# A change to a kernel

A Trainium2 kernel in raw Bass. Each change is traced through the code before it is run; then its result is given, and at the end why.

## The inputs

From the reference program:

~~~python
kernel_name = 'mk_seq_postln_d1_jaxref_r4_8566f2'
~~~

The reference program's inputs, by name, type and shape:

~~~text
L0_attn_q: float32 [4, 2048, 256]
L0_attn_in_proj_weight: float32 [768, 256]
L0_attn_in_proj_bias: float32 [768]
L0_attn_out_w: float32 [256, 256]
L0_attn_out_b: float32 [256]
L0_attn_rel_pe: float32 [129, 16]
L0_ffn_Wr: float32 [8, 256]
L0_ffn_Wqkv: float32 [8, 256, 384]
L0_ffn_Wo: float32 [8, 128, 256]
~~~

## The kernel

This version passes the check below. Parts that the changes do not touch are left out, as marked.

~~~python
from contextlib import ExitStack
import numpy as np
import concourse.bass as bass
from concourse import mybir
F32 = mybir.dt.float32
BF16 = mybir.dt.bfloat16
I32 = mybir.dt.int32
ALU = mybir.AluOpType
ACT = mybir.ActivationFunctionType
AX = mybir.AxisListType
P = 128
B, L, E = 4, 2048, 256
H, D, K = 16, 16, 64
NH = B * H
NT = L // P
# ... lines 16 to 20 left out
NC = L // CH
TC = CH // P
SK_TILE = P * (3 * P + 1)
VW = D + 1
NE, HP, TOP = 8, 128, L // 8
# ... lines 26 to 44 left out
def attention(nc, q_parts, ka_parts, kb_parts, pe_parts, values, skew, heads_out, pairs=NH):
    with ExitStack() as ctx:
        sb = lambda name, shape, dt: ctx.enter_context(nc.sbuf_tensor("a_" + name, shape, dt))
        ps = lambda name, shape, dt: ctx.enter_context(nc.psum_tensor("a_" + name, shape, dt))
        sem = lambda name: ctx.enter_context(nc.semaphore("a_" + name))
# ... lines 50 to 69 left out
        ps_a = ps("ps_a", [P, 2 * CH], F32)
        ps_b = ps("ps_b", [P, 2 * CH], F32)
        ps_t = [ps(f"ps_t{j}", [P, CH], F32) for j in range(2)]
        ps_acc = ps("ps_acc", [P, CH], F32)
        ps_misc = ps("ps_misc", [P, CH], F32)
        const_done = sem("const_done")
# ... lines 76 to 78 left out
        loaded = [sem(f"loaded{j}") for j in range(3)]
# ... lines 80 to 104 left out
        def load_queries(eng, dst, s, done):
            row = 0
            for part, many in ((0, 3), (1, 2), (2, 1)):
                src = q_parts[bass.ds(s, 1), part:part + 1, :, :].rearrange("s a d l -> (s a) d l")
                eng.dma_start(dst[row:row + many * D, :], src.broadcast_to([many, D, L])).then_inc(done, 16)
# ... lines 110 to 117 left out
        def _(sp):
# ... lines 119 to 122 left out
            def load_pair(s, j):
                load_queries(sp, q_stack[j], s, loaded[j])
                load_keys(sp, ka[j], ka_parts, s, loaded[j])
                load_keys(sp, kb[j], kb_parts, s, loaded[j])
# ... lines 127 to 132 left out
            def store_shift(s, j, c):
                sp.wait_ge(shift_kept, NC * s + c + 1)
                for part in range(2):
                    sp.dma_start(q_stack[j][KROWS + part:KROWS + part + 1, c * CH:(c + 1) * CH],
                                 shift_rows[part * TC:(part + 1) * TC, c, :]).then_inc(shift_loaded[c], 16)
# ... lines 138 to 188 left out
        def _(pool):
# ... lines 190 to 196 left out
            for m in (ident, ident_b):
                pool.affine_select(out=m[:, :], in_=m[:, :], compare_op=ALU.not_equal, fill=1.0, base=0,
                                   pattern=[[-1, P]], channel_multiplier=1).then_inc(const_done, 1)
# ... lines 200 to 203 left out
            def chunk_shift(s, j, c):
                pool.wait_ge(shift_ready, NC * s + c + 1)
                ts = slice(c * TC, (c + 1) * TC)
                shift = neg_shift[:, ts].rearrange("p (t w) -> p t w", w=1).broadcast_to([P, TC, RB])
                pool.tensor_tensor(s_win[j][:, ts, :], s_win[j][:, ts, :], shift, ALU.add).then_inc(win_shifted, 1)
                pool.wait_ge(win_shifted, NC * s + c + 1)
            def sum_quarters(s, c):
                n, rows = NC * s + c, slice(0, D + 1)
                pool.wait_ge(acc_kept, n + 1)
                for g in range(1, 4):
                    part = slice(32 * g, 32 * g + D + 1)
                    pool.tensor_tensor(acc[rows, c % 2, g, :], acc[part, c % 2, 0, :], zeros[part, :], ALU.add).then_inc(acc_step, 1)
# ... lines 216 to 219 left out
                if not (isinstance(s, int) and s == 0 and c < 2):
# ... lines 221 to 239 left out
        def _(act):
            def exps(s, t):
                if t >= 2:
                    act.wait_ge(av_done, NT * s + t - 1)
                else:
                    act.wait_ge(av_done, NT * s + t - 1) if not isinstance(s, int) or s > 0 else None
# ... lines 246 to 254 left out
            def keep_acc(s, c):
                act.wait_ge(av_done, NT * s + TC * (c + 1))
                if not (isinstance(s, int) and s == 0 and c < 2):
# ... lines 258 to 284 left out
        def _(dve):
            def small(ins):
                ins.then_inc(dve_step, 1)
            def chunk_parts(s, c):
                ts = slice(c * TC, (c + 1) * TC)
                base = (NC * s + c) * 3
                dve.wait_ge(max_b, NT * s + (c + 1) * TC)
                small(dve.tensor_reduce(neg_max[:, ts], maxima[:, ts, :], AX.X, ALU.max, negate=True))
                dve.wait_ge(dve_step, base + 1)
                small(dve.tensor_copy(max_parts[:, c, 0, :], neg_max[:, ts]))
                dve.wait_ge(dve_step, base + 2)
                small(dve.tensor_tensor(max_parts[:, c, 1, :], neg_max[:, ts], max_parts[:, c, 0, :], ALU.subtract))
                dve.wait_ge(dve_step, base + 3)
# ... lines 298 to 309 left out
            def keep_shift(s, c):
                dve.wait_ge(shift_turned, NC * s + c + 1)
                if not (isinstance(s, int) and s == 0):
# ... lines 313 to 338 left out
        def _(pe):
            def pass1_bank(s, j, t, bank):
                half, out = (half_a, ps_a) if bank < 2 else (half_b, ps_b)
                if bank % 2 == 0 and not (isinstance(s, int) and s == 0 and t == 0):
# ... lines 343 to 354 left out
            def pass2_unit(s, j, t, k):
                c, n = t // TC, 4 * (t % TC) + k
                unit = 4 * NT * s + 4 * t + k
                if not (isinstance(s, int) and s == 0 and t == 0 and k < 2):
# ... lines 359 to 365 left out
                at = 0
                while at < TC:
                    if kinds[at] is None:
                        q = tiles[at]
                        w = window_blocks(q).index(n)
                        last = pe.transpose(out[:, at * P:(at + 1) * P], s_win[j][:, q, w * P:(w + 1) * P], ident[:, :])
                        at += 1
                        continue
                    to = at + 1
                    while to < TC and kinds[to] is not None and (kinds[to] == kinds[at]):
                        to += 1
                    src = (kb if kinds[at] else ka)[j]
                    last = pe.matmul(out[:, at * P:to * P], src[0:KROWS + 2, n * P:(n + 1) * P],
                                     q_stack[j][0:KROWS + 2, (tiles[0] + at) * P:(tiles[0] + to) * P],
                                     start=True, stop=True)
                    at = to
                last.then_inc(scores_t, 1)
            def bias_pair(s, j, pair, n, shifts):
                if pair == 0:
                    pe.wait_ge(qb_loaded[j], 48 * n)
                if not (isinstance(s, int) and s == 0 and pair == 0):
# ... lines 387 to 394 left out
            def turn_shift(s, c, biases):
                pe.wait_ge(shift_ready, NC * s + c + 1)
                pe.wait_ge(bias_kept, biases)
                if not (isinstance(s, int) and s == 0 and c == 0):
# ... lines 399 to 401 left out
            def step(s, j, fills, bias=True, pass1=True, pass2=True, before=True):
                if pass1:
                    pe.wait_ge(loaded[j], 144 * fills[1])
# ... lines 405 to 433 left out
            def weigh_half(s, j, t, half, fill):
                c, cols = t // TC, slice(half * CH // 2, (half + 1) * CH // 2)
                if half == 0:
                    pe.wait_ge(exp_done, 4 * NT * s + 4 * t + 4)
                    if t % TC == 0 and not (isinstance(s, int) and s == 0 and c == 0):
                        pe.wait_ge(acc_kept, NC * s + c)
                    if t == 0:
                        pe.wait_ge(v_loaded[j], 16 * fill)
# ... lines 442 to 465 left out
def project(nc, x_t, w_t, b_cols, b_rows, pe_t, q_parts, ka_parts, kb_parts, pe_parts, values):
    with ExitStack() as ctx:
        sb = lambda name, shape, dt: ctx.enter_context(nc.sbuf_tensor("p_" + name, shape, dt))
        ps = lambda name, shape, dt: ctx.enter_context(nc.psum_tensor("p_" + name, shape, dt))
        sem = lambda name: ctx.enter_context(nc.semaphore("p_" + name))
# ... lines 471 to 474 left out
        w_sb = sb("w_sb", [P, 2, 3 * E], F32)
# ... lines 476 to 487 left out
        ps_q = [ps(f"ps_q{j}", [P, CH], F32) for j in range(2)]
        ps_k = [ps(f"ps_k{j}", [P, CH], F32) for j in range(2)]
        ps_v = [ps(f"ps_v{j}", [P, 2, E], F32) for j in range(2)]
        w_loaded = sem("w_loaded")
# ... lines 492 to 509 left out
        def _(sp):
            sp.dma_start(w_sb[:, :, :], w_t.rearrange("(h p) n -> p h n", p=P)).then_inc(w_loaded, 16)
# ... lines 512 to 516 left out
            sp.dma_start(v_bias[:, :], b_rows[2:3, :].broadcast_to([P, E])).then_inc(b_loaded, 16)
# ... lines 518 to 523 left out
            def store_half(b, g, half):
# ... lines 525 to 527 left out
                def put(dst, a, lo, hi, tensor, at):
                    sp.dma_start(dst[pair, a, :, lo:hi], parts[g][:, a, tensor, at:at + hi - lo]).then_inc(parts_out[g], 16)
# ... lines 530 to 538 left out
            def store_values(b, j, g):
                sp.wait_ge(v_kept, UB * b + NC * (g + 1))
                tiles = slice(g * NT // 2, (g + 1) * NT // 2)
# ... lines 542 to 560 left out
        def _(pool):
            for j in range(2):
                pool.memset(v_sb[j][:, :, :, D:D + 1], 1.0).then_inc(v_const, 1)
            with pool.Fori(0, B) as b:
                for g in range(2):
                    for c in range(NC):
                        pool.wait_ge(second_done, UB * b + NC * g + c + 1)
                        cols = slice(c * CH, (c + 1) * CH)
# ... lines 569 to 588 left out
        def _(dve):
            dve.wait_ge(b_loaded, 16 * (3 + GH))
            dve.tensor_scalar(unit_bias[:, :, 0], bias_cols[:, 0:2], 0.25, None, ALU.mult).then_inc(biases, 1)
# ... lines 592 to 596 left out
            dve.tensor_scalar(pe_win[:, 2 * K:RB], pe_sb[:, 2 * K:2 * K + 1].broadcast_to([D, RB - 2 * K]), pe_sb[:, 0:1], None,
# ... lines 598 to 607 left out
            with dve.Fori(0, B // 2) as i:
                for j in range(2):
                    b = 2 * i + j
                    for g in range(2):
# ... lines 612 to 614 left out
                        for c in range(NC):
                            u = UB * b + NC * g + c
                            cols = slice(c * CH, (c + 1) * CH)
# ... lines 618 to 630 left out
        def _(pe):
            pe.wait_ge(w_loaded, 16)
            with pe.Fori(0, B // 2) as i:
                for j in range(2):
                    b = 2 * i + j
                    pe.wait_ge(x_loaded[j], 16 * (i + 1))
                    for g in range(2):
                        for c in range(NC):
                            u = UB * b + NC * g + c
                            pe.wait_ge(whole_done, u - 1) if g or c else pe.wait_ge(whole_done, u)
                            for k in range(2):
                                pe.matmul(ps_q[c % 2][:, :], w_sb[:, k, g * P:(g + 1) * P],
                                          x_sb[j][:, k, HALF + c * CH:HALF + (c + 1) * CH], start=k == 0, stop=k == 1)
                            for k in range(2):
                                last = pe.matmul(ps_k[c % 2][:, :], w_sb[:, k, E + g * P:E + (g + 1) * P],
# ... lines 646 to 648 left out
                            for t in range(2):
                                n = 2 * (NC * g + c) + t
                                for k in range(2):
                                    last = pe.matmul(ps_v[c % 2][:, t, :], x_sb[j][:, k, n * P:(n + 1) * P],
                                                     w_sb[:, k, 2 * E:3 * E], start=k == 0, stop=k == 1)
                            last.then_inc(v_ready, 1)
def merge(nc, heads_in, x_in, wo_t, ob_row, wr_t, turns, recips, x_rows, x_sum, logits_out):
    with ExitStack() as ctx:
        sb = lambda name, shape, dt: ctx.enter_context(nc.sbuf_tensor("m_" + name, shape, dt))
        ps = lambda name, shape, dt: ctx.enter_context(nc.psum_tensor("m_" + name, shape, dt))
        sem = lambda name: ctx.enter_context(nc.semaphore("m_" + name))
# ... lines 660 to 669 left out
        wo = sb("wo", [P, 2, E], F32)
        wr = sb("wr", [P, 2, NE], F32)
# ... lines 672 to 680 left out
        logits = sb("logits", [P, B * NT, NE], F32)
        ps_y = [ps(f"ps_y{j}", [P, TC, E], F32) for j in range(2)]
        ps_xt = ps("ps_xt", [P, 2, CH], F32)
        ps_l = ps("ps_l", [P, B * NT, NE], F32)
        const_done = sem("const_done")
        w_loaded = sem("w_loaded")
# ... lines 687 to 708 left out
        def _(sp):
            sp.dma_start(wo[:, :, :], wo_t.rearrange("(h p) n -> p h n", p=P)).then_inc(w_loaded, 16)
            sp.dma_start(wr[:, :, :], wr_t.rearrange("(h p) n -> p h n", p=P)).then_inc(w_loaded, 16)
            sp.dma_start(ob[:, :], ob_row.broadcast_to([P, E])).then_inc(w_loaded, 16)
            def load_heads(b, c, j):
                cols = slice(c * CH, (c + 1) * CH)
                for half in range(2):
                    pair = bass.ds(b * H + half * GH, GH)
                    sp.dma_start(num[j][:, half, :], heads_in[pair, 0:D, cols]).then_inc(in_loaded[j], 16)
                    sp.dma_start(inv[j][:, half, :], recips[pair, cols].rearrange("h (a l) -> h a l", a=1).broadcast_to([GH, D, CH])).then_inc(in_loaded[j], 16)
# ... lines 719 to 721 left out
            def store(b, c, j):
                sp.wait_ge(x_done, NC * b + c + 1)
                rows = slice(c * CH, (c + 1) * CH)
# ... lines 725 to 759 left out
        def _(pool):
            pool.memset(ident[:, :], 0.0).then_inc(const_done, 1)
            pool.wait_ge(const_done, 1)
            pool.affine_select(out=ident[:, :], in_=ident[:, :], compare_op=ALU.not_equal, fill=1.0, base=0,
                               pattern=[[-1, P]], channel_multiplier=1).then_inc(const_done, 1)
            pool.wait_ge(w_loaded, 48)
            with pool.Fori(0, U // 2) as i:
                for j in range(2):
                    u = 2 * i + j
                    pool.wait_ge(in_loaded[j], 16 * LOADS * (i + 1))
                    pool.tensor_tensor(x_old[j][:, :, :], x_old[j][:, :, :],
                                       ob[:, :].rearrange("p (a e) -> p a e", a=1).broadcast_to([P, TC, E]), ALU.add).then_inc(x_plus, 1)
# ... lines 772 to 783 left out
        def _(dve):
            dve.wait_ge(den_loaded, 16 * B)
            dve.reciprocal(den[:, :, :], den[:, :, :]).then_inc(den_step, 1)
            def normalize(i, j):
                dve.wait_ge(in_loaded[j], 16 * LOADS * (i + 1))
                dve.tensor_tensor(attn[j][:, :, :], num[j][:, :, :], inv[j][:, :, :], ALU.mult).then_inc(attn_done, 1)
            def layer_norm(i, j):
# ... lines 791 to 803 left out
                dve.scalar_tensor_tensor(diff[:, :], diff[:, :], 0.25, diff[:, :], ALU.mult, ALU.mult)
                dve.tensor_scalar(squares[:, :], squares[:, :], 1.0 / E, EPS, ALU.mult, ALU.add)
                dve.tensor_scalar(mean[:, :], mean[:, :], 0.5, None, ALU.mult).then_inc(dve_step, 1)
# ... lines 807 to 811 left out
                if not isinstance(u, int) or u > 1:
                    dve.wait_ge(x_out[j], 32 * i)
                if not isinstance(u, int) or u > 1:
                    dve.wait_ge(xt_ready, u - 1)
                for t in range(TC):
                    last = dve.tensor_scalar(x_new[j][:, t, :], y[j][:, t, :], mean[:, t:t + 1], rstd[:, t:t + 1], ALU.subtract, ALU.mult)
# ... lines 818 to 832 left out
        def _(pe):
            pe.wait_ge(const_done, 2)
            pe.wait_ge(w_loaded, 48)
            def project_out(i, j):
                u = 2 * i + j
                pe.wait_ge(attn_done, u + 1)
                if not isinstance(u, int) or u > 1:
                    pe.wait_ge(y_kept, u - 1)
                for t in range(TC):
                    for k in range(2):
                        last = pe.matmul(ps_y[j][:, t, :], attn[j][:, k, t * P:(t + 1) * P], wo[:, k, :], start=k == 0, stop=k == 1)
                last.then_inc(y_ready, 1)
            def turn_rows(i, j):
                u = 2 * i + j
                pe.wait_ge(x_done, u + 1)
                if not isinstance(u, int) or u > 0:
# ... lines 849 to 853 left out
            def router_logits(i, j):
                u = 2 * i + j
                pe.wait_ge(xt_kept, u + 1)
                for t in range(TC):
                    at = bass.ds(TC * u + t, 1) if not isinstance(u, int) else slice(TC * u + t, TC * u + t + 1)
                    for k in range(2):
                        last = pe.matmul(ps_l[:, at, :], x_new_t[j][:, k, t * P:(t + 1) * P], wr[:, k, :],
# ... lines 861 to 875 left out
def route(nc, logits_in, idx_out, gate_out):
    with ExitStack() as ctx:
        sb = lambda name, shape, dt: ctx.enter_context(nc.sbuf_tensor("r_" + name, shape, dt))
        ps = lambda name, shape, dt: ctx.enter_context(nc.psum_tensor("r_" + name, shape, dt))
        sem = lambda name: ctx.enter_context(nc.semaphore("r_" + name))
        BE = B * NE
        BITS = 30
        UNROLL = 6
        R = TOP // 16
        COLS = [P, B, NT, NE]
# ... lines 886 to 888 left out
        above = sb("above", COLS, BF16)
        equal = sb("equal", COLS, BF16)
        order = sb("order", COLS, F32)
        before = sb("before", COLS, F32)
        chosen = sb("chosen", COLS, BF16)
        place = sb("place", [P, BE, NT], F32)
        thr = sb("thr", [P, B, 1, NE], I32)
        cand = sb("cand", [P, B, 1, NE], I32)
        take = sb("take", [P, B, 1, NE], I32)
        bit = [sb(f"bit{j}", [P, B, 1, NE], I32) for j in range(2)]
        next_low = sb("next_low", [P, B, 1, NE], I32)
        need = sb("need", [P, B, 1, NE], F32)
        ones = sb("ones", [P, P], BF16)
        earlier = sb("earlier", [P, P], BF16)
        place_i = sb("place_i", [P, BE * NT], I32)
        row_i = sb("row_i", [P, BE * NT], I32)
        row = sb("row", [P, BE * NT], F32)
        col = sb("col", [P, BE * NT], F32)
        count_up = sb("count_up", [P, 1, R], F32)
        token = sb("token", [P, BE, NT], F32)
# ... lines 909 to 916 stand in the diff
        idx_f = sb("idx_f", [P, 2, BE], F32)
        idx = sb("idx", [P, 2, BE], I32)
        gates = sb("gates", [P, 2, BE], F32)
# ... lines 920 to 927 stand in the diff
        step = sem("step")
        search = sem("search")
        hits = sem("hits")
        counted = sem("counted")
        ranked = sem("ranked")
        onehots = sem("onehots")
        tokens_in = sem("tokens_in")
        tabled = sem("tabled")
        table_kept = sem("table_kept")
        spread_done = sem("spread_done")
        picks = sem("picks")
        spread_used = sem("spread_used")
        out_done = sem("out_done")
        block = ctx.enter_context(nc.Block())
        @block.sync
        def _(sp):
            sp.dma_start(gate[:, :, :, :].rearrange("p b t e -> p (b t e)"), logits_in).then_inc(loaded, 16)
            sp.wait_ge(spread_used, 5)
            sp.dma_start(idx_out, idx[:, :, :].rearrange("p h n -> p (h n)")).then_inc(out_done, 16)
            sp.dma_start(gate_out, gates[:, :, :].rearrange("p h n -> p (h n)")).then_inc(out_done, 16)
            sp.wait_ge(out_done, 32)
        @block.gpsimd
        def _(pool):
            pool.memset(ones[:, :], 1.0).then_inc(const_done, 1)
            pool.iota(count_up[:, :, :], pattern=[[0, 1], [1, R]], base=0, channel_multiplier=0,
                      allow_small_or_imprecise_dtypes=True).then_inc(const_done, 1)
            pool.iota(token[:, :, :].rearrange("p (b e) t -> p b e t", b=B), pattern=[[L, B], [0, NE], [P, NT]], base=0,
                      channel_multiplier=1, allow_small_or_imprecise_dtypes=True).then_inc(const_done, 1)
            pool.memset(spread[:, :, :], 1.0).then_inc(const_done, 1)
            pool.memset(diag[:, :, :], 0.0).then_inc(const_done, 1)
            pool.wait_ge(const_done, 5)
            pool.affine_select(out=earlier[:, :], in_=ones[:, :], compare_op=ALU.is_gt, fill=0.0, base=0,
# ... lines 960 to 970 stand in the diff
                pool.tensor_tensor(facts[:, cols, 0, :], in_col[:, cols, :],
                                   token[:, :, :].rearrange("p n (t a) -> p (n t) a", a=1)[:, cols, :].broadcast_to([P, NE * NT, R]),
                                   ALU.mult).then_inc(tokens_in, 1)
        @block.scalar
        def _(act):
            act.wait_ge(loaded, 16)
            act.activation(rest[:, :, :, :], gate[:, :, :, :], ACT.Exp, scale=-1.0).then_inc(exp_done, 1)
        chain = [0]
        @block.vector
        def _(dve):
            def link(ins):
                chain[0] += 1
                ins.then_inc(step, 1)
                dve.wait_ge(step, chain[0])
            def prefix(flags, n):
                dve.wait_ge(ranked, n)
                link(dve.memset(before[:, :, 0, :], 0.0))
                for t in range(1, NT):
                    link(dve.tensor_tensor(before[:, :, t, :], before[:, :, t - 1, :], ps_all[:, :, t - 1, :], ALU.add))
                link(dve.tensor_tensor(order[:, :, :, :], before[:, :, :, :], ps_in[:, :, :, :], ALU.add))
            wide = lambda a: a.broadcast_to(COLS)
# ... lines 992 to 998 left out
            with dve.Fori(0, BITS // UNROLL) as turn:
                for k in range(UNROLL):
                    i, now, then = UNROLL * turn + k, bit[k % 2], bit[1 - k % 2]
                    dve.tensor_tensor(hit[:, :, :, :], gate[:, :, :, :], wide(cand[:, :, :, :].bitcast(F32)), ALU.is_ge).then_inc(hits, 1)
# ... lines 1003 to 1006 left out
                    dve.wait_ge(counted, i + 1)
                    dve.scalar_tensor_tensor(take[:, :, 0, :], ps_count[:, :, :], TOP - 0.5, now[:, :, 0, :], ALU.is_ge, ALU.mult).then_inc(search, 1)
                    dve.wait_ge(search, 3 * i + 2)
                    dve.tensor_tensor(cand[:, :, :, :], next_low[:, :, :, :], take[:, :, :, :], ALU.bitwise_or).then_inc(search, 1)
                    dve.wait_ge(search, 3 * i + 3)
            link(dve.tensor_tensor(thr[:, :, :, :], thr[:, :, :, :], take[:, :, :, :], ALU.bitwise_or))
            low = wide(thr[:, :, :, :].bitcast(F32))
            dve.tensor_tensor(above[:, :, :, :], gate[:, :, :, :], low, ALU.is_gt)
            dve.tensor_tensor(equal[:, :, :, :], gate[:, :, :, :], low, ALU.is_equal).then_inc(hits, 1)
            dve.wait_ge(counted, BITS + 1)
            link(dve.tensor_scalar(need[:, :, 0, :], ps_count[:, :, :], -1.0, float(TOP), ALU.mult, ALU.add))
            prefix(equal, 1)
            link(dve.tensor_tensor(order[:, :, :, :], order[:, :, :, :], wide(need[:, :, :, :]), ALU.is_lt))
            link(dve.tensor_tensor(order[:, :, :, :], order[:, :, :, :], equal[:, :, :, :], ALU.mult))
            dve.tensor_tensor(chosen[:, :, :, :], order[:, :, :, :], above[:, :, :, :], ALU.add).then_inc(hits, 1)
            prefix(chosen, 2)
            link(dve.scalar_tensor_tensor(order[:, :, :, :].rearrange("p b t e -> p (b t e)"),
                                          order[:, :, :, :].rearrange("p b t e -> p (b t e)"), 1.0,
                                          chosen[:, :, :, :].rearrange("p b t e -> p (b t e)"), ALU.add, ALU.mult))
            link(dve.tensor_scalar(place[:, :, :].rearrange("p (b e) t -> p b t e", b=B), order[:, :, :, :], -1.0, None, ALU.add))
            link(dve.tensor_copy(place_i[:, :], place[:, :, :].rearrange("p n t -> p (n t)")))
# ... lines 1028 to 1034 stand in the diff
            for b in range(B):
                cols = slice(b * NE * NT, (b + 1) * NE * NT)
                each = count_up[:, :, :].broadcast_to([P, NE * NT, R])
                dve.tensor_tensor(in_row[:, cols, :], spot(row, cols), each, ALU.is_equal).then_inc(onehots, 1)
                dve.tensor_tensor(in_col[:, cols, :], spot(col, cols), each, ALU.is_equal).then_inc(onehots, 1)
                dve.wait_ge(onehots, 3 * b + 2)
                dve.tensor_tensor(facts[:, cols, 1, :], in_col[:, cols, :],
# ... lines 1042 to 1054 stand in the diff
            dve.tensor_copy(idx[:, :, :], idx_f[:, :, :]).then_inc(spread_used, 1)
        @block.tensor
        def _(pe):
            def count(flags):
                for t in range(NT):
                    last = pe.matmul(ps_count[:, :, :], ones[:, :], flags[:, :, t, :], start=t == 0, stop=t == NT - 1)
                return last
# ... lines 1062 to 1068 stand in the diff
                    count(hit).then_inc(counted, 1)
            pe.wait_ge(hits, BITS + 1)
            count(above).then_inc(counted, 1)
            rank(equal)
            pe.wait_ge(hits, BITS + 2)
            rank(chosen)
# ... lines 1075 to 1091 stand in the diff
        ps = lambda name, shape, dt: ctx.enter_context(nc.psum_tensor("e_" + name, shape, dt))
        sem = lambda name: ctx.enter_context(nc.semaphore("e_" + name))
        U = B * NE
        SCALE = float(HP) ** -0.5
        LOW = -3.0e38
        HR = ROT // 2
        idx_all = sb("idx_all", [P, 2, B, NE], I32)
        gate_all = sb("gate_all", [P, 2, B, NE], F32)
        w_sb = sb("w_sb", [P, 2, NE, 3 * HP], F32)
        wo_sb = sb("wo_sb", [P, NE, E], F32)
        mask = sb("mask", [P, 3, P], F32)
        ident = sb("ident", [P, P], F32)
        pool_waiter = sb("pool_waiter", [1, 2], F32)
        dve_waiter = sb("dve_waiter", [1, 1], F32)
        idx = [sb(f"idx{j}", [P, 2], I32) for j in range(4)]
        idx_add = [sb(f"idx_add{j}", [P, 2], I32) for j in range(4)]
        xg = [sb(f"xg{j}", [P, 2, XR], F32) for j in range(4)]
        xg_t = [sb(f"xg_t{j}", [P, 2, TOP], F32) for j in range(2)]
        by_cos = sb("by_cos", [P, 2, 2, ROT], F32)
        by_sin = sb("by_sin", [P, 2, 2, ROT], F32)
# ... lines 1112 to 1117 left out
        sums = [sb(f"sums{j}", [P, 2], F32) for j in range(4)]
        factor = [sb(f"factor{j}", [P, 2], F32) for j in range(2)]
        prob = [sb(f"prob{j}", [P, 3, P], F32) for j in range(2)]
        prob_t = [sb(f"prob_t{j}", [P, 3, P], F32) for j in range(2)]
        av_t = [sb(f"av_t{j}", [P, TOP], F32) for j in range(2)]
        y = [sb(f"y{j}", [P, 2, E], F32) for j in range(4)]
        G = L // (2 * P)
        rows = [sb(f"rows{h}", [P, G, E], F32) for h in range(2)]
        stats = sb("stats", [P, G, 6], F32)
        mean = [sb(f"mean{h}", [P, G], F32) for h in range(2)]
        diff = sb("diff", [P, G], F32)
        squares = sb("squares", [P, G], F32)
        var = [sb(f"var{h}", [P, G], F32) for h in range(2)]
        std = [sb(f"std{h}", [P, G], F32) for h in range(2)]
        rstd = sb("rstd", [P, G], F32)
        ps_xt = ps("ps_xt", [P, 2, TOP], F32)
        ps_qkv = ps("ps_qkv", [P, 2, 4 * HP], F32)
        ps_qkt = ps("ps_qkt", [P, 2, TOP], F32)
        ps_s = ps("ps_s", [P, 3, P], F32)
        ps_pt = ps("ps_pt", [P, 3, P], F32)
# ... lines 1138 to 1143 stand in the diff
        xt_ready, xt_kept = sem("xt_ready"), sem("xt_kept")
        qkv_ready = sem("qkv_ready")
        turned = sem("turned")
        rotated = sem("rotated")
        plain = sem("plain")
        qkt_ready, qkt_kept = sem("qkt_ready"), sem("qkt_kept")
        s_ready, s_kept, top_done = sem("s_ready"), sem("s_kept"), sem("top_done")
        prob_done = sem("prob_done")
        pt_ready, pt_kept = sem("pt_ready"), sem("pt_kept")
        av_ready, av_kept = sem("av_ready"), sem("av_kept")
        y_ready, y_kept = sem("y_ready"), sem("y_kept")
        inv_done = sem("inv_done")
        factor_done = sem("factor_done")
        added = sem("added")
        rows_in = [sem(f"rows_in{h}") for h in range(2)]
        norm_step = sem("norm_step")
        var_done, std_done, rows_done = sem("var_done"), sem("std_done"), sem("rows_done")
        rows_out = [sem(f"rows_out{h}") for h in range(2)]
        block = ctx.enter_context(nc.Block())
        def run(eng, stages, norms=()):
            def at(turn, c):
                for lag, stage in stages:
                    e = (c - lag) % NE
                    b = turn + (c - lag - e) // NE
                    if not isinstance(turn, int) or 0 <= b < B:
                        stage(NE * b + e, b, e)
                for when, stage in norms:
                    if c == when and (not isinstance(turn, int) or turn >= 2):
                        stage(turn - 2)
            for n in range(2 * NE):
                at(n // NE, n % NE)
            with eng.Fori(2, B) as turn:
                for c in range(NE):
                    at(turn, c)
            for n in range(U, U + 2 * NE):
                at(n // NE, n % NE)
        def free(eng, done, count):
            if not isinstance(count, int) or count > 0:
                eng.wait_ge(done, count)
        @block.sync
# ... lines 1184 to 1192 stand in the diff
                sp.wait_ge(added, 32 * NE * (b + 1))
                for h in range(2):
                    if b > 0:
                        sp.wait_ge(rows_out[h], 16 * b)
                    sp.dma_start(rows[h][:, :, :].rearrange("p g e -> p (g e)"), sums_of[b, h]).then_inc(rows_in[h], 16)
                for h in range(2):
                    sp.wait_ge(rows_done, 2 * b + h + 1)
                    sp.dma_start(out_of[b, h], rows[h][:, :, :].rearrange("p g e -> p (g e)")).then_inc(rows_out[h], 16)
            for h in range(2):
                sp.wait_ge(rows_out[h], 16 * B)
        @block.gpsimd
        def _(pool):
            pool.memset(ident[:, :], 0.0).then_inc(const_done, 1)
            pool.memset(mask[:, :, :], 0.0).then_inc(const_done, 1)
            pool.wait_ge(const_done, 2)
            pool.affine_select(out=ident[:, :], in_=ident[:, :], compare_op=ALU.not_equal, fill=1.0, base=0,
                               pattern=[[-1, P]], channel_multiplier=1).then_inc(const_done, 1)
# ... lines 1210 to 1216 stand in the diff
                pool.wait_ge(idx_done, u + 1)
                pool.tensor_tensor(pool_waiter[:, 0:1], ident[0:1, 0:1], ident[0:1, 0:1], ALU.add)
                for h in range(2):
                    pool.indirect_dma_start(xg[e % 4][:, h, :], None, x_rows, bass.IndirectOffsetOnAxis(ap=idx[e % 4][:, h:h + 1], axis=0)).then_inc(got[e % 4], 16)
            def scatter(u, b, e):
                free(pool, added, 32 * u)
                pool.tensor_copy(idx_add[e % 4][:, :], idx_all[:, :, bass.ds(b, 1), e].rearrange("p h b -> p (h b)")).then_inc(idx_add_done, 1)
                pool.wait_ge(y_kept, u + 1)
                pool.wait_ge(idx_add_done, u + 1)
                pool.tensor_tensor(pool_waiter[:, 1:2], ident[0:1, 0:1], ident[0:1, 0:1], ALU.add)
                for h in range(2):
                    pool.indirect_dma_start(x_sum, bass.IndirectOffsetOnAxis(ap=idx_add[e % 4][:, h:h + 1], axis=0), y[e % 4][:, h, :], None,
                                            compute_op=ALU.add).then_inc(added, 16)
            run(pool, [(0, gather), (8, scatter)])
            pool.wait_ge(added, 32 * U)
# ... lines 1232 to 1238 stand in the diff
                for h in range(2):
                    for k in range(2):
# ... lines 1241 to 1246 stand in the diff
                for h in range(2):
                    for k in range(2):
                        last = pe.matmul(ps_qkv[:, h, 0:3 * HP], xg_t[e % 2][:, k, h * P:(h + 1) * P], w_sb[:, k, e, :],
                                         start=k == 0, stop=k == 1)
                last.then_inc(qkv_ready, 1)
            def turn_qk(u, b, e):
                pe.wait_ge(rotated, u + 1)
                pe.wait_ge(plain, u + 1)
                free(pe, qkt_kept, u)
                for h in range(2):
                    for k in range(2):
                        last = pe.transpose(ps_qkt[:, k, h * P:(h + 1) * P], qk[e % 2][:, h, k, :], ident[:, :])
                last.then_inc(qkt_ready, 1)
            def scores(u, b, e):
                pe.wait_ge(qkt_kept, u + 1)
                free(pe, s_kept, u)
                t = qk_t[e % 2]
                pe.matmul(ps_s[:, 0, :], t[:, 0, 0:P], t[:, 1, 0:P], start=True, stop=True)
                pe.matmul(ps_s[:, 1:3, :], t[:, 0, P:2 * P], t[:, 1, :], start=True, stop=True).then_inc(s_ready, 1)
            def turn_probs(u, b, e):
                pe.wait_ge(prob_done, u + 1)
                free(pe, pt_kept, u)
                for n in range(3):
                    last = pe.transpose(ps_pt[:, n, :], prob[e % 2][:, n, :], ident[:, :])
                last.then_inc(pt_ready, 1)
            def weigh(u, b, e):
                pe.wait_ge(pt_kept, u + 1)
                free(pe, av_kept, u)
# ... lines 1275 to 1280 stand in the diff
                    last = pe.matmul(ps_y[:, h, :], av_t[e % 2][:, h * P:(h + 1) * P], wo_sb[:, e, :], start=True, stop=True)
                last.then_inc(y_ready, 1)
            run(pe, [(7, out), (6, weigh), (5, turn_probs), (4, scores), (3, turn_qk), (2, qkv), (1, turn_x)])
        @block.scalar
        def _(act):
            def keep_xt(u, b, e):
                act.wait_ge(xt_ready, u + 1)
                free(act, qkv_ready, u - 1)
                act.activation(xg_t[e % 2][:, :, :], ps_xt[:, :, :], ACT.Copy).then_inc(xt_kept, 1)
            def keep_plain(u, b, e):
                act.wait_ge(qkv_ready, u + 1)
                free(act, qkt_ready, u - 1)
                free(act, av_ready, u - 3)
                act.activation(qk[e % 2][:, :, :, ROT:HP],
                               ps_qkv[:, :, 0:2 * HP].rearrange("p h (k d) -> p h k d", k=2)[:, :, :, ROT:HP], ACT.Copy)
                act.activation(v[e % 4][:, :, :], ps_qkv[:, :, 2 * HP:3 * HP], ACT.Copy).then_inc(plain, 1)
            def keep_qkt(u, b, e):
                act.wait_ge(qkt_ready, u + 1)
                free(act, s_ready, u - 1)
                act.activation(qk_t[e % 2][:, :, :], ps_qkt[:, :, :], ACT.Copy).then_inc(qkt_kept, 1)
# ... lines 1301 to 1305 left out
                               accum_out=sums[e % 4][:, 0:1])
                act.activation(prob[e % 2][:, 1:3, :], s_masked[e % 2][:, 1:3, :], ACT.Exp, bias=neg_top[e % 2][:, 1:2], scale=SCALE,
                               accum_out=sums[e % 4][:, 1:2]).then_inc(prob_done, 1)
            def keep_av(u, b, e):
                act.wait_ge(av_ready, u + 1)
                free(act, y_ready, u - 1)
                act.activation(av_t[e % 2][:, :], ps_av[:, :], ACT.Copy).then_inc(av_kept, 1)
            def keep_y(u, b, e):
                act.wait_ge(y_ready, u + 1)
                act.wait_ge(factor_done, u + 1)
                free(act, added, 32 * (u - 3))
                for h in range(2):
                    last = act.activation(y[e % 4][:, h, :], ps_y[:, h, :], ACT.Copy, scale=factor[e % 2][:, h:h + 1])
                last.then_inc(y_kept, 1)
            def root(h):
                def stage(b):
                    act.wait_ge(var_done, 2 * b + h + 1)
                    act.activation(std[h][:, :], var[h][:, :], ACT.Sqrt).then_inc(std_done, 1)
                return stage
            run(act, [(7, keep_y), (6, keep_av), (4, softmax), (3, keep_qkt), (2, keep_plain), (1, keep_xt)],
                norms=[(3, root(0)), (6, root(1))])
# ... lines 1327 to 1333 stand in the diff
                free(dve, rotated, u)
                src = ps_qkv[:, :, 0:2 * HP].rearrange("p h (k d) -> p h k d", k=2)[:, :, :, 0:ROT]
                for dst, at in ((by_cos, E), (by_sin, E + ROT)):
                    last = dve.tensor_tensor(dst[:, :, :, :], src,
                                             xg[e % 4][:, :, at:at + ROT].rearrange("p h (k d) -> p h k d", k=1).broadcast_to([P, 2, 2, ROT]),
                                             ALU.mult)
                last.then_inc(turned, 1)
                dve.wait_ge(turned, u + 1)
                free(dve, qkt_ready, u - 1)
                dve.tensor_tensor(qk[e % 2][:, :, :, 0:HR], by_cos[:, :, :, 0:HR], by_sin[:, :, :, HR:ROT], ALU.subtract)
                dve.tensor_tensor(qk[e % 2][:, :, :, HR:ROT], by_cos[:, :, :, HR:ROT], by_sin[:, :, :, 0:HR], ALU.add).then_inc(rotated, 1)
            def mask_scores(u, b, e):
                dve.wait_ge(s_ready, u + 1)
                free(dve, prob_done, u - 1)
                dve.memset(dve_waiter[:, :], 0.0)
                for h in range(2):
                    cols = slice(0, 1) if h == 0 else slice(1, 3)
                    last = dve.tensor_tensor_reduce(out=s_masked[e % 2][:, cols, :], in0=ps_s[:, cols, :], in1=mask[:, cols, :], scale=1.0,
                                                    scalar=LOW, op0=ALU.add, op1=ALU.max, accum_out=top[e % 2][:, h:h + 1])
                last.then_inc(s_kept, 1)
                dve.wait_ge(s_kept, u + 1)
                dve.tensor_scalar(neg_top[e % 2][:, :], top[e % 2][:, :], -SCALE, None, ALU.mult).then_inc(top_done, 1)
# ... lines 1356 to 1359 left out
            def gate(u, b, e):
# ... lines 1361 to 1364 left out
                dve.tensor_tensor(factor[e % 2][:, :], factor[e % 2][:, :],
                                  gate_all[:, :, bass.ds(b, 1), e].rearrange("p h b -> p (h b)"), ALU.mult).then_inc(factor_done, 1)
# ... lines 1367 to 1372 left out
            def variance(h):
                def stage(b):
# ... lines 1375 to 1383 left out
                    dve.scalar_tensor_tensor(diff[:, :], diff[:, :], 0.25, diff[:, :], ALU.mult, ALU.mult)
                    dve.tensor_scalar(squares[:, :], squares[:, :], 1.0 / E, EPS, ALU.mult, ALU.add)
                    dve.tensor_scalar(mean[h][:, :], mean[h][:, :], 0.5, None, ALU.mult).then_inc(norm_step, 1)
# ... lines 1387 to 1389 left out
            def normalize(h):
                def stage(b):
# ... lines 1392 to 1394 left out
                    for t in range(G):
                        last = dve.tensor_scalar(rows[h][:, t, :], rows[h][:, t, :], mean[h][:, t:t + 1], rstd[:, t:t + 1],
                                                 ALU.subtract, ALU.mult)
# ... lines 1398 to 1408 left out
def post_norm_block(nc, x, x_t, w_t, b_cols, b_rows, pe_t, wo_t, ob_row, wr_t, turns, wqkv, wo, x_out):
# ... lines 1410 to 1420 left out
    logits = dram("logits", (P, B * NT * NE), F32)
    idx = dram("idx", (P, 2 * B * NE), I32)
    gates = dram("gates", (P, 2 * B * NE), F32)
# ... lines 1424 to 1427 left out
    experts(nc, x_rows.rearrange("b t e -> (b t) e"), x_sum.rearrange("b t e -> (b t) e"), idx, gates, wqkv, wo, x_out)
def kernel(**inputs):
# ... lines 1430 to 1433 left out
    arrays = {
# ... lines 1435 to 1444 left out
        "wqkv": inputs["L0_ffn_Wqkv"],
        "wo": inputs["L0_ffn_Wo"],
# ... lines 1447 to 1453 left out
~~~

## The check

Each version is built for the chip and then run in the instruction-level simulator with its race detector on. The run must end, and the outputs must be finite and agree with the reference within bounds. A version can fail by a data race, a semaphore race, a deadlock, NaN or inf, wrong values, a read of memory that it has not written, or a refusal by the build. The simulator fills memory that was never written with NaN and refuses most reads of bytes that still belong to an earlier tile.

## Change 1, to the kernel above

~~~diff
--- before.py
+++ after.py
@@ -909,8 +909,8 @@
         in_row = sb("in_row", [P, BE * NT, R], F32)
         in_col = sb("in_col", [P, BE * NT, R], F32)
         facts = sb("facts", [P, BE * NT, 2, R], F32)
-        table = sb("table", [R, 2, BE, R], F32)
-        spread = sb("spread", [R, 2, P], F32)
+        table = sb("table", [P, 2, BE // 4, R], F32)
+        spread = sb("spread", [P, 2, P], F32)
         diag = sb("diag", [P, P // R, R], F32)
         own = sb("own", [P, 1, R], F32)
         picked = sb("picked", [P, 4, BE, R], F32)
@@ -920,8 +920,8 @@
         ps_count = ps("ps_count", [P, B, NE], F32)
         ps_in = ps("ps_in", COLS, F32)
         ps_all = ps("ps_all", COLS, F32)
-        ps_table = ps("ps_table", [R, BE, 2, R], F32)
-        ps_spread = [ps(f"ps_spread{h}", [P, BE, R], F32) for h in range(2)]
+        ps_table = ps("ps_table", [P, BE // 4, 2, R], F32)
+        ps_spread = [ps(f"ps_spread{h}", [P, BE // 4, 4, R], F32) for h in range(2)]
         loaded = sem("loaded")
         const_done = sem("const_done")
         exp_done = sem("exp_done")
@@ -960,11 +960,13 @@
                                pattern=[[1, P]], channel_multiplier=-1).then_inc(const_done, 1)
             pool.affine_select(out=diag[:, :, :], in_=diag[:, :, :], compare_op=ALU.not_equal, fill=1.0, base=0,
                                pattern=[[-R, P // R], [-1, R]], channel_multiplier=1).then_inc(const_done, 1)
-            pool.affine_select(out=spread[:, :, :], in_=spread[:, :, :], compare_op=ALU.is_ge, fill=0.0, base=0,
-                               pattern=[[P, 2], [1, P]], channel_multiplier=-R).then_inc(const_done, 1)
-            pool.wait_ge(const_done, 8)
-            pool.affine_select(out=spread[:, :, :], in_=spread[:, :, :], compare_op=ALU.is_ge, fill=0.0, base=R - 1,
-                               pattern=[[-P, 2], [-1, P]], channel_multiplier=R).then_inc(const_done, 1)
+            for g in range(4):
+                part = spread[32 * g:32 * g + R, :, :]
+                pool.affine_select(out=part, in_=part, compare_op=ALU.is_ge, fill=0.0, base=0,
+                                   pattern=[[P, 2], [1, P]], channel_multiplier=-R).then_inc(const_done, 1)
+                pool.wait_ge(const_done, 8 + 2 * g)
+                pool.affine_select(out=part, in_=part, compare_op=ALU.is_ge, fill=0.0, base=R - 1,
+                                   pattern=[[-P, 2], [-1, P]], channel_multiplier=R).then_inc(const_done, 1)
             for b in range(B):
                 cols = slice(b * NE * NT, (b + 1) * NE * NT)
                 pool.wait_ge(onehots, 3 * b + 2)
@@ -1028,7 +1030,7 @@
             link(dve.tensor_scalar(row_i[:, :], place_i[:, :], R.bit_length() - 1, None, ALU.arith_shift_right))
             link(dve.tensor_copy(row[:, :], row_i[:, :]))
             link(dve.scalar_tensor_tensor(col[:, :], row[:, :], -float(R), place[:, :, :].rearrange("p n t -> p (n t)"), ALU.mult, ALU.add))
-            dve.wait_ge(const_done, 9)
+            dve.wait_ge(const_done, 15)
             dve.tensor_reduce(own[:, 0, :], diag[:, :, :].rearrange("p q r -> p r q"), AX.X, ALU.add)
             link(dve.tensor_copy(place[:, :, :].rearrange("p (b e) t -> p b t e", b=B), gate[:, :, :, :]))
             spot = lambda a, cols: a[:, cols].rearrange("p (n a) -> p n a", a=1).broadcast_to([P, NE * NT, R])
@@ -1042,13 +1044,14 @@
                                   place[:, :, :].rearrange("p n (t a) -> p (n t) a", a=1)[:, cols, :].broadcast_to([P, NE * NT, R]),
                                   ALU.mult).then_inc(onehots, 1)
             dve.wait_ge(tabled, 1)
-            for v in range(2):
-                last = dve.tensor_copy(table[:, v, :, :], ps_table[:, :, v, :])
+            for g in range(4):
+                part = slice(32 * g, 32 * g + R)
+                last = dve.tensor_copy(table[part, :, :, :], ps_table[part, :, :, :].rearrange("r m v c -> r v m c"))
             last.then_inc(table_kept, 1)
             for n in range(4):
                 h, v = n // 2, n % 2
                 dve.wait_ge(spread_done, n + 1)
-                dve.tensor_tensor(picked[:, n, :, :], ps_spread[v][:, :, :], own[:, :, :].broadcast_to([P, BE, R]), ALU.mult).then_inc(picks, 1)
+                dve.tensor_tensor(picked[:, n, :, :], ps_spread[v][:, :, :, :].rearrange("p m g c -> p (m g) c"), own[:, :, :].broadcast_to([P, BE, R]), ALU.mult).then_inc(picks, 1)
                 dve.wait_ge(picks, n + 1)
                 dve.tensor_reduce((gates if v else idx_f)[:, h, :], picked[:, n, :, :], AX.X, ALU.add).then_inc(spread_used, 1)
             dve.wait_ge(spread_used, 4)
@@ -1062,7 +1065,7 @@
             def rank(flags):
                 pe.matmul(ps_in[:, :, :, :], earlier[:, :], flags[:, :, :, :], start=True, stop=True)
                 pe.matmul(ps_all[:, :, :, :], ones[:, :], flags[:, :, :, :], start=True, stop=True).then_inc(ranked, 1)
-            pe.wait_ge(const_done, 9)
+            pe.wait_ge(const_done, 15)
             with pe.Fori(0, BITS // UNROLL) as turn:
                 for k in range(UNROLL):
                     pe.wait_ge(hits, UNROLL * turn + k + 1)
@@ -1075,17 +1078,22 @@
             for b in range(B):
                 pe.wait_ge(onehots, 3 * b + 3)
                 pe.wait_ge(tokens_in, b + 1)
-                for n in range(b * NE, (b + 1) * NE):
+                for m in range(b * NE // 4, (b + 1) * NE // 4):
                     for t in range(NT):
-                        last = pe.matmul(ps_table[:, n, :, :], in_row[:, NT * n + t, :], facts[:, NT * n + t, :, :],
-                                         start=t == 0, stop=t == NT - 1)
+                        for g in range(4):
+                            at = NT * (4 * m + g) + t
+                            last = pe.matmul(ps_table[32 * g:32 * g + R, m, :, :], in_row[:, at, :], facts[:, at, :, :],
+                                             start=t == 0, stop=t == NT - 1)
             last.then_inc(tabled, 1)
             pe.wait_ge(table_kept, 1)
             for n in range(4):
                 h, v = n // 2, n % 2
                 if n >= 2:
                     pe.wait_ge(spread_used, n - 1)
-                pe.matmul(ps_spread[v][:, :, :], spread[:, h, :], table[:, v, :, :], start=True, stop=True).then_inc(spread_done, 1)
+                for g in range(4):
+                    part = slice(32 * g, 32 * g + R)
+                    last = pe.matmul(ps_spread[v][:, :, g, :], spread[part, h, :], table[part, v, :, :], start=True, stop=True)
+                last.then_inc(spread_done, 1)
 def experts(nc, x_rows, x_sum, idx_in, gate_in, wqkv, wo, x_out):
     with ExitStack() as ctx:
         sb = lambda name, shape, dt: ctx.enter_context(nc.sbuf_tensor("e_" + name, shape, dt))
@@ -1138,6 +1146,7 @@
         ps_av = ps("ps_av", [P, TOP], F32)
         ps_y = ps("ps_y", [P, 2, E], F32)
         loaded = sem("loaded")
+        w_loaded, wo_loaded = sem("w_loaded"), sem("wo_loaded")
         const_done = sem("const_done")
         idx_done, idx_add_done = sem("idx_done"), sem("idx_add_done")
         got = [sem(f"got{j}") for j in range(4)]
@@ -1184,9 +1193,9 @@
         def _(sp):
             sp.dma_start(idx_all[:, :, :, :].rearrange("p h b e -> p (h b e)"), idx_in).then_inc(loaded, 16)
             sp.dma_start(gate_all[:, :, :, :].rearrange("p h b e -> p (h b e)"), gate_in).then_inc(loaded, 16)
-            for k in range(2):
-                sp.dma_start(w_sb[:, k, :, :], wqkv[:, k * P:(k + 1) * P, :].rearrange("e p n -> p e n")).then_inc(loaded, 16)
-            sp.dma_start(wo_sb[:, :, :], wo.rearrange("e p n -> p e n")).then_inc(loaded, 16)
+            for e in range(NE):
+                sp.dma_start(w_sb[:, :, e, :], wqkv[e, :, :].rearrange("(k p) n -> p k n", p=P)).then_inc(w_loaded, 16)
+                sp.dma_start(wo_sb[:, e, :], wo[e, :, :]).then_inc(wo_loaded, 16)
             sums_of = x_sum.rearrange("(b h p g) e -> b h p (g e)", b=B, h=2, g=G)
             out_of = x_out.rearrange("b (h p g) e -> b h p (g e)", h=2, g=G)
             for b in range(B):
@@ -1210,7 +1219,7 @@
             for block_of in (0, 2):
                 pool.affine_select(out=mask[:, block_of, :], in_=mask[:, block_of, :], compare_op=ALU.is_ge, fill=LOW, base=0,
                                    pattern=[[-1, P]], channel_multiplier=1).then_inc(const_done, 1)
-            pool.wait_ge(loaded, 80)
+            pool.wait_ge(loaded, 32)
             def gather(u, b, e):
                 free(pool, rotated, u - 3)
                 pool.tensor_copy(idx[e % 4][:, :], idx_all[:, :, bass.ds(b, 1), e].rearrange("p h b -> p (h b)")).then_inc(idx_done, 1)
@@ -1232,7 +1241,6 @@
         @block.tensor
         def _(pe):
             pe.wait_ge(const_done, 5)
-            pe.wait_ge(loaded, 80)
             def turn_x(u, b, e):
                 pe.wait_ge(got[e % 4], 32 * (2 * b + e // 4 + 1))
                 free(pe, xt_kept, u)
@@ -1241,6 +1249,8 @@
                         last = pe.transpose(ps_xt[:, k, h * P:(h + 1) * P], xg[e % 4][:, h, k * P:(k + 1) * P], ident[:, :])
                 last.then_inc(xt_ready, 1)
             def qkv(u, b, e):
+                if isinstance(b, int) and b == 0:
+                    pe.wait_ge(w_loaded, 16 * (e + 1))
                 pe.wait_ge(xt_kept, u + 1)
                 free(pe, turned, u)
                 free(pe, plain, u)
@@ -1275,6 +1285,8 @@
                 pe.matmul(ps_av[:, :], v[e % 4][:, 0, :], prob_t[e % 2][:, 0:2, :], start=True, stop=False)
                 pe.matmul(ps_av[:, P:2 * P], v[e % 4][:, 1, :], prob_t[e % 2][:, 2, :], start=False, stop=True).then_inc(av_ready, 1)
             def out(u, b, e):
+                if isinstance(b, int) and b == 0:
+                    pe.wait_ge(wo_loaded, 16 * (e + 1))
                 pe.wait_ge(av_kept, u + 1)
                 free(pe, y_kept, u)
                 for h in range(2):
@@ -1327,7 +1339,7 @@
         @block.vector
         def _(dve):
             dve.wait_ge(const_done, 5)
-            dve.wait_ge(loaded, 80)
+            dve.wait_ge(loaded, 32)
             def rotate(u, b, e):
                 dve.wait_ge(plain, u + 1)
                 dve.wait_ge(got[e % 4], 32 * (2 * b + e // 4 + 1))
~~~

### Trace

**Step 1, the hunks in order.**
- `table` becomes `[P, 2, BE // 4, R]` and `spread` becomes `[P, 2, P]`.
- `ps_table` becomes `[P, 8, 2, R]` and each `ps_spread[h]` becomes `[P, 8, 4, R]`.
- Pool builds `spread` in four parts at partitions 32g. `const_done` grows from 9 to 15, and the DVE and PE waits follow it.
- DVE copies `table` in four partition groups and reads `ps_spread` through `p (m g) c`.
- PE fills `ps_table` at output partitions 32g and fills `ps_spread[v]` with four matmuls.
- `experts` gains `w_loaded` and `wo_loaded`. Sixteen DMAs replace three, and the `loaded` waits fall from 80 to 32 on Pool and DVE and vanish on PE.
- `qkv` and `out` gain waits of `16 * (e + 1)` for b = 0.

**Step 2, constants.** TOP = 2048 // 8 = 256, R = 16, BE = 32, BE // 4 = 8. `table` holds 2·8·16·4 = 1024 bytes per partition against 4096 before, and `spread` stays at 1024. `ps_table` is 1 KiB. `ps_spread[h]` is 8·4·16·4 = 2048 bytes, exactly one bank, as before. Space does not grow.

**Step 3, `const_done`.** Does each wait fit its count? Five initial increments are followed by `earlier` (6) and `diag` (7). For g = 0 the first select gives 8, the wait is for 8, and the second gives 9. For g = 1 they are 10, wait 10, 11. For g = 3 they are 14, wait 14, 15. The initial memset of the whole `spread` lies behind `pool.wait_ge(const_done, 5)`. The final 15 matches both consumers.

**Step 4, contents of `spread`.** With the channel counted from the start of the operand, row 32g + r satisfies 0 ≤ 128h + i − 16r ≤ 15. That selects r = (128h + i) // 16, the same map as before, in each group. The printed code does not define the channel's origin for a sliced operand; the reading from the operand's start is taken here. Rows 16 to 31 of each group stay at 1.0 and are never read.

**Step 5, table matmuls.** The output `ps_table[32 * g:32 * g + R, m, :, :]` has M = 16 and 32 columns. `at = NT * (4 * m + g) + t` maps expert n = 4m + g. For b = 0, m is 0..1 and n is 0..7. For b = 3, m is 6..7 and n is 24..31. This matches the facts guarded by `onehots` 3b+3 and `tokens_in` b+1.
Could one group's start clear another's bits? At t = 0 four starts are issued, one per g. The Trainium skill's PSUM page gives the zero region as bank by quadrants written, so each start touches only quadrant g. The next m begins only after t = 15 of the previous m, so no open sum is cut. Different column tiles may share a bank. The groups are sound.

**Step 6, the DVE copy.** `ps_table[part, ...]` rearranged to `r v m c` is [16, 2, 8, 16], equal to `table[part, :, :, :]`. Source and destination start in the same partitions. `last.then_inc(table_kept, 1)` follows four copies on one in-order engine. All rows read were written by the matmuls behind `tabled`.

**Step 7, spread matmuls.** For each g the weights `spread[part, h, :]` are [16, 128], the moving operand is [16, 8·16], and the output `ps_spread[v][:, :, g, :]` is [128, 8, 16]. Flattening (m g) gives n = 4m + g, so the `own` product and the reduction keep the expert order. Each region is written by one complete matmul. Later starts clear bits but not data, so values hold.
Can the four collide? Their operands start at partitions 0, 32, 64 and 96, which are different row tiles, and all write all 128 partitions of one bank, back to back without a wait. The PSUM page says that writes from different row tiles of one tiling mode into one bank and quadrant raise a collision on silicon. No line separates them, so this is a real hazard of kind B. Whether the check reports a conflict between two instructions of the same queue is not shown by the code. The suspicion stays open.

**Step 8, reuse of `ps_spread`.** At n = 2, PE waits for `spread_used` 1, the reduction after the first read of bank 0. At n = 3 it waits for 2. Both banks are free when overwritten.

**Step 9, the smaller `loaded` wait.** `loaded` receives 16 from `idx_all` and 16 from `gate_all`. Pool and DVE wait for 32, the full sum, before reading them. PE reads neither. Of the loaded data and the constants, PE needs only `w_sb`, `wo_sb`, `ident` and gathered rows.

**Step 10, the weight shapes.** `w_sb[:, :, e, :]` is [128, 2, 384], and `wqkv[e]` as `(k p) n -> p k n` is the same. `wo_sb[:, e, :]` and `wo[e]` are both [128, 256]. `run` unrolls turns 0 and 1: `qkv` has lag 2, so n = 2..9 gives e = 0..7 with b the integer 0. `out` has lag 7, giving n = 7..14. All sixteen waits are emitted, and later turns are covered by the wait for 128.

**Step 11, what meets `w_loaded` 16?** SP issues e = 0..7 with no wait between them, each DMA adding 16 to the same `w_loaded`. At the first trip PE executes `pe.wait_ge(w_loaded, 16 * (e + 1))` with value 16 and reads `w_sb[:, k, 0, :]`. Does 16 prove that DMA 0 landed? The Trainium skill's DMA page states that completion is not FIFO per issuing engine, and that two in-flight DMAs sharing one semaphore can satisfy a wait with the later DMA's increments.
For e = 0, fifteen increments of DMA 0 and one of DMA 1 already give 16. For e = 3, 64 can include parts of DMA 4 and onward. Only e = 7, at 128, is the full sum. `wo_loaded` repeats the pattern with `wo_sb[:, e, :]` in `out`.
Does another wait close it? `xt_kept`, `turned` and `plain` concern gathered rows and PSUM. None depends on a weight DMA. The removed `pe.wait_ge(loaded, 80)` was the full total, which alone closed this.

**Step 12, comparison of the printed waits.** `w_loaded` in `merge` is awaited at its total, 48. `got` has one semaphore per slot, and `scatter` waits for `added` 32u before its next DMAs. The new partial waits lack such a boundary.

**Step 13, weighing.** The partial waits on `w_loaded` and `wo_loaded` admit different sets of increments, and the weight read is then unordered with its own DMA. A race detector should name this as an ambiguous semaphore wait. The row-tile bank sharing in `route` comes earlier in the program and is the rival, but it lies inside one engine's queue, where detection is less sure. No deadlock, shape fault or value error was found. The forecast is a semaphore race at the weight waits in `experts`.

Verdict before the run: it fails with a semaphore race (chance of passing: 22 in 100).

### Result

The version failed with a data race.

~~~text
PsumBankConflict: PSUM bank conflict (core 0): PE WRITE(r_ps_spread0) and the earlier PE WRITE(r_ps_spread0) both use PSUM bank 4, partitions 0-31, and nothing orders them: the earlier instruction is PE instruction #23285 and engine PE is only synchronized with PE instructions through #23284. PSUM collision: two Tensor Engine matmuls from different row tiles (stationary operands at SBUF partitions 0 and 32, tiling mode 32x128) write the same PSUM bank quadrant (partitions 0-127 and 0-127) without ordering. The PE array runs different row tiles of one tiling mode concurrently; on trn2 this is NRT error 1004 (PSUM_COLLISION) at 4 or more fp32 columns per matmul and silently wrong sums at 1-2 columns.
Prior Instruction I-11079 :  PE Matmult wait:S[r_table_kept]>=1 out=[dt.float32@r_ps_spread0_set:[[512, 128], [64, 8], [1, 16]]] in=[dt.float32@r_table_set:[[256, 16], [1, 128]], dt.float32@r_spread_set:[[256, 16], [1, 128]]] start_tensor_calc=True stop_tensor_calc=True tile_size=(32, 128) tile_position=(0, 0) 
Current Instruction I-11080 :  PE Matmult out=[dt.float32@r_ps_spread0_set+16:[[512, 128], [64, 8], [1, 16]]] in=[dt.float32@r_table_set+8192:[[256, 16], [1, 128]], dt.float32@r_spread_set+8192:[[256, 16], [1, 128]]] start_tensor_calc=True stop_tensor_calc=True tile_size=(32, 128) tile_position=(32, 0) 
~~~

## Trying a fix

Step 7 found this: PE #23285 (row tile 32) writes `r_ps_spread0`, bank 4, unordered after row tile 0; PE is synchronized only through #23284. Each matmul needs a completion wait. Step 11's shared `w_loaded` and `wo_loaded` need one semaphore per expert; two spare banks cannot separate four row tiles.

~~~diff
--- before.py
+++ after.py
@@ -1051,5 +1051,5 @@
             for n in range(4):
                 h, v = n // 2, n % 2
-                dve.wait_ge(spread_done, n + 1)
+                dve.wait_ge(spread_done, 4 * (n + 1))
                 dve.tensor_tensor(picked[:, n, :, :], ps_spread[v][:, :, :, :].rearrange("p m g c -> p (m g) c"), own[:, :, :].broadcast_to([P, BE, R]), ALU.mult).then_inc(picks, 1)
                 dve.wait_ge(picks, n + 1)
@@ -1093,6 +1093,6 @@
                 for g in range(4):
                     part = slice(32 * g, 32 * g + R)
-                    last = pe.matmul(ps_spread[v][:, :, g, :], spread[part, h, :], table[part, v, :, :], start=True, stop=True)
-                last.then_inc(spread_done, 1)
+                    pe.matmul(ps_spread[v][:, :, g, :], spread[part, h, :], table[part, v, :, :], start=True, stop=True).then_inc(spread_done, 1)
+                    pe.wait_ge(spread_done, 4 * n + g + 1)
 def experts(nc, x_rows, x_sum, idx_in, gate_in, wqkv, wo, x_out):
     with ExitStack() as ctx:
@@ -1147,5 +1147,6 @@
         ps_y = ps("ps_y", [P, 2, E], F32)
         loaded = sem("loaded")
-        w_loaded, wo_loaded = sem("w_loaded"), sem("wo_loaded")
+        w_loaded = [sem(f"w_loaded{e}") for e in range(NE)]
+        wo_loaded = [sem(f"wo_loaded{e}") for e in range(NE)]
         const_done = sem("const_done")
         idx_done, idx_add_done = sem("idx_done"), sem("idx_add_done")
@@ -1195,6 +1196,6 @@
             sp.dma_start(gate_all[:, :, :, :].rearrange("p h b e -> p (h b e)"), gate_in).then_inc(loaded, 16)
             for e in range(NE):
-                sp.dma_start(w_sb[:, :, e, :], wqkv[e, :, :].rearrange("(k p) n -> p k n", p=P)).then_inc(w_loaded, 16)
-                sp.dma_start(wo_sb[:, e, :], wo[e, :, :]).then_inc(wo_loaded, 16)
+                sp.dma_start(w_sb[:, :, e, :], wqkv[e, :, :].rearrange("(k p) n -> p k n", p=P)).then_inc(w_loaded[e], 16)
+                sp.dma_start(wo_sb[:, e, :], wo[e, :, :]).then_inc(wo_loaded[e], 16)
             sums_of = x_sum.rearrange("(b h p g) e -> b h p (g e)", b=B, h=2, g=G)
             out_of = x_out.rearrange("b (h p g) e -> b h p (g e)", h=2, g=G)
@@ -1251,5 +1252,5 @@
             def qkv(u, b, e):
                 if isinstance(b, int) and b == 0:
-                    pe.wait_ge(w_loaded, 16 * (e + 1))
+                    pe.wait_ge(w_loaded[e], 16)
                 pe.wait_ge(xt_kept, u + 1)
                 free(pe, turned, u)
@@ -1287,5 +1288,5 @@
             def out(u, b, e):
                 if isinstance(b, int) and b == 0:
-                    pe.wait_ge(wo_loaded, 16 * (e + 1))
+                    pe.wait_ge(wo_loaded[e], 16)
                 pe.wait_ge(av_kept, u + 1)
                 free(pe, y_kept, u)
~~~

Each spread matmul now completes before the next row tile starts. `spread_done` reaches 16 over four passes, and DVE waits for 4, 8, 12 and 16, so its counts fit. Each weight wait counts the full 16 of exactly one DMA. Fourteen semaphores are added, which should fit. The remaining risk is a fault in `route` or `experts` that the conflict hid; the printed counts, shapes and value maps speak against one. Chance of passing: 88 in 100.

The patched version passed the check.

The pass confirms the waits between row tiles; it was not run on a chip. The patch cures both faults, but gives up row-tile overlap, and the wait after g = 3 is more than needed. The weight hunks were not tested alone. "PE #23285 (row tile 32)" is false: #23285 is the earlier matmul, row tile 0. "cannot separate" is false too: with both `ps_spread` banks, two spare ones would make four. "Need one semaphore per expert" is too strict: a wait for the full 128 on each shared semaphore would also be safe.

## Why change 1 failed

The rule stands in the Trainium skill's PSUM page: different row tiles may not write one bank and quadrant at the same time, and disjoint columns do not help. A chip would be harmed: each matmul writes 8·16 = 128 fp32 columns, above the 4 at which error 1004 arises. Before the change, one matmul over 16 partitions filled each `ps_spread[v]`, so a single row tile wrote the bank.

The trace in hindsight. Step 7 found the fault, with the right page rule, operands and bank, and then left it open. Step 13 went wrong: it ranked the collision below the semaphore wait because "it lies inside one engine's queue, where detection is less sure". Nothing was checked for that. Step 7 had already called this a real hazard, and the trace itself placed `route` before `experts`, so this fault is met first.

Steps 11 and 12 name a second fault: `pe.wait_ge(w_loaded, 16 * (e + 1))` and its `wo_loaded` twin. For e below 7, a later DMA's increments are ordered neither after the wait nor after the increments that it counts, so the fault is real in the code. The first run stopped earlier, and the patched version gives each DMA its own semaphore, so no run shows whether the check would report it. Step 11 is wrong that PE's removed wait "alone closed this": the removed `pool.wait_ge(loaded, 80)` closed it too, since PE's weight reads come after Pool's gathers through `got` and `xt_kept`. The counts in steps 2, 3, 5 and 10 hold.

To carry over. When matmuls of one tiling mode take operands that start in different row tiles (at partitions 0, 32, 64 or 96), check that no two of those row tiles write the same PSUM bank and quadrant without a wait or an explicit drain between them. Program order on TensorE does not separate them, and disjoint columns do not either.
